# A change to a kernel

A Trainium2 kernel in Tile for eight cores. Each change is traced through the code before it is run; then its result is given, and at the end why.

## The inputs

From the reference program:

~~~python
kernel_name = 'mk_audio_tower_d1_tok_aud1d1024_r4_793f22'
~~~

The reference program's inputs, by name, type and shape, before any split over the cores:

~~~text
x: bfloat16 [16, 4000]
L0_tok_W_h: bfloat16 [512, 32]
L0_tok_b_h: bfloat16 [512]
L0_tok_W_o: bfloat16 [256, 512]
L0_tok_b_o: bfloat16 [256]
L0_tok_W_r: bfloat16 [256, 32]
L0_tok_b_r: bfloat16 [256]
L0_attn_W_dq: bfloat16 [256, 64]
L0_attn_W_uq: bfloat16 [64, 256]
L0_attn_W_dkv: bfloat16 [256, 64]
L0_attn_W_uk: bfloat16 [64, 256]
L0_attn_W_uv: bfloat16 [64, 256]
L0_attn_W_o: bfloat16 [256, 256]
L0_ffn_router_w: bfloat16 [256, 8]
L0_ffn_router_b: bfloat16 [8]
L0_ffn_w1: bfloat16 [8, 256, 1024]
L0_ffn_b1: bfloat16 [8, 1024]
L0_ffn_w2: bfloat16 [8, 1024, 256]
L0_ffn_b2: bfloat16 [8, 256]
~~~

## The kernel

This version passes the check below.

~~~python
import concourse.bass as bass
import concourse.tile as tile
from concourse import mybir
from concourse.replica_groups import get_cc_xor_peer_info
BF = mybir.dt.bfloat16
F32 = mybir.dt.float32
F16 = mybir.dt.float16
I32 = mybir.dt.int32
U32 = mybir.dt.uint32
U16 = mybir.dt.uint16
ACT = mybir.ActivationFunctionType
ALU = mybir.AluOpType
AX = mybir.AxisListType
ENG = mybir.EngineType
MESH = ("core_a", "core_b", "hbm")
NEG = -1.0e30
T = 125
def input_shard_spec():
    return {"x": (MESH, None)}
def kernel(tc, ins, outs):
    nc = tc.nc
    out = outs[0][:, :, :]
    W = {k.replace("L0_", ""): v[tuple(slice(None) for _ in v.shape)] for k, v in ins.items()}
    def after(later, earlier):
        tc.add_manual_dep(later.ins, earlier.ins.name,
                          mybir.DependencyInfo(mybir.DependencyClass.NoSync, mybir.DependencyReason.DATA),
                          reason="issue order")
        return later
    with tc.tile_pool(name="const", bufs=1) as cp, \
            tc.tile_pool(name="work", bufs=2) as wp, \
            tc.tile_pool(name="hid", bufs=4) as hp, \
            tc.tile_pool(name="big", bufs=2) as bp, \
            tc.tile_pool(name="ps", bufs=8, space=bass.MemoryType.PSUM) as pp:
        pid = nc.partition_id()
        xin = cp.tile([T, 4, 16], BF, name="xin")
        nc.sync.dma_start(out=xin[:], in_=W["x"].flatten().rearrange("(t p f) -> p t f", t=4, p=T))
        wh_n = cp.tile([128, 4, 32], BF, name="wh_n")
        nc.scalar.dma_start(out=wh_n[:], in_=W["tok_W_h"].rearrange("(i p) f -> p i f", p=128))
        whT = cp.tile([34, 512], BF, name="whT")
        nc.sync.dma_start(out=whT[32:33, :], in_=W["tok_b_h"].unsqueeze(0))
        wo_n = cp.tile([128, 2, 512], BF, name="wo_n")
        nc.scalar.dma_start(out=wo_n[:], in_=W["tok_W_o"].rearrange("(i p) f -> p i f", p=128))
        wr_n = cp.tile([128, 2, 32], BF, name="wr_n")
        nc.sync.dma_start(out=wr_n[:], in_=W["tok_W_r"].rearrange("(i p) f -> p i f", p=128))
        wrT = cp.tile([34, 256], BF, name="wrT")
        nc.sync.dma_start(out=wrT[32:33, :], in_=W["tok_b_o"].unsqueeze(0))
        nc.sync.dma_start(out=wrT[33:34, :], in_=W["tok_b_r"].unsqueeze(0))
        wd = cp.tile([128, 2, 128], BF, name="wd")
        nc.sync.dma_start(out=wd[:, :, 0:64], in_=W["attn_W_dq"].rearrange("(c p) f -> p c f", p=128))
        nc.sync.dma_start(out=wd[:, :, 64:128], in_=W["attn_W_dkv"].rearrange("(c p) f -> p c f", p=128))
        wu = cp.tile([128, 256], BF, name="wu")
        nc.sync.dma_start(out=wu[0:64, :], in_=W["attn_W_uq"])
        nc.sync.dma_start(out=wu[64:128, :], in_=W["attn_W_uk"])
        wv = cp.tile([128, 256], BF, name="wv")
        nc.sync.dma_start(out=wv[64:128, :], in_=W["attn_W_uv"])
        wo2 = cp.tile([128, 4, 256], BF, name="wo2")
        wo_src = W["attn_W_o"].rearrange("(g j d) f -> j d g f", g=4, j=4)
        wo2_fill = nc.vector.memset(wo2[:], 0.0)
        for j in range(4):
            nc.sync.dma_start(out=wo2[32 * j:32 * j + 16, :, :], in_=wo_src[j])
        rw = cp.tile([128, 2, 8], BF, name="rw")
        nc.sync.dma_start(out=rw[:], in_=W["ffn_router_w"].rearrange("(c p) f -> p c f", p=128))
        rb = cp.tile([128, 8], BF, name="rb")
        nc.sync.dma_start(out=rb[:], in_=W["ffn_router_b"].partition_broadcast(128))
        b1n = cp.tile([8, 1024], BF, name="b1n")
        nc.sync.dma_start(out=b1n[:], in_=W["ffn_b1"])
        b2r = cp.tile([128, 8, 256], BF, name="b2r")
        nc.sync.dma_start(out=b2r[:].rearrange("p e f -> p (e f)"), in_=W["ffn_b2"].flatten().partition_broadcast(128))
        w1 = cp.tile([128, 8, 2, 1024], BF, name="w1")
        w2 = cp.tile([128, 8, 8, 256], BF, name="w2")
        for e in range(8):
            nc.sync.dma_start(out=w1[:, e], in_=W["ffn_w1"][e].rearrange("(c p) f -> p c f", p=128))
            nc.sync.dma_start(out=w2[:, e], in_=W["ffn_w2"][e].rearrange("(c p) f -> p c f", p=128))
        filler = cp.tile([128, 500], BF, name="filler")
        nc.vector.memset(filler[:], 0.0)
        ident = cp.tile([128, 128], BF, name="ident")
        nc.gpsimd.memset(ident[:], 1.0)
        nc.gpsimd.affine_select(out=ident[:], in_=ident[:], pattern=[[-1, 128]], compare_op=ALU.is_equal,
                                fill=0.0, base=0, channel_multiplier=1)
        xcT = cp.tile([34, 500], BF, name="xcT")
        after(wo2_fill, nc.vector.memset(xcT[:], 1.0))
        maskS = cp.tile([T, T], BF, name="maskS")
        nc.vector.memset(maskS[:], 0.0)
        nc.gpsimd.affine_select(out=maskS[:], in_=maskS[:], pattern=[[-1, T]], compare_op=ALU.is_ge,
                                fill=NEG, base=0, channel_multiplier=1)
        maskT = cp.tile([T, T], BF, name="maskT")
        nc.vector.memset(maskT[:], 0.0)
        last_select = nc.gpsimd.affine_select(out=maskT[:], in_=maskT[:], pattern=[[1, T]], compare_op=ALU.is_ge,
                                              fill=NEG, base=0, channel_multiplier=-1)
        onecol = cp.tile([128, 4, 32], F32, name="onecol_src")
        nc.vector.memset(onecol[:], 0.0)
        nc.vector.memset(onecol[:, :, 16:17], 1.0)
        ones32 = cp.tile([T, 32], BF, name="ones32")
        nc.vector.memset(ones32[:], 1.0)
        epsc = cp.tile([128, 1], F32, name="epsc")
        nc.vector.memset(epsc[:], 1e-5)
        wuq = cp.tile([128, 4, 4, 32], BF, name="wuq")
        mpad = cp.tile([T, 4, 4, 128], BF, name="mpad")
        vpad = cp.tile([T, 4, 16, 32], BF, name="vpad")
        for t_ in (wuq, mpad, vpad):
            after(nc.gpsimd.memset(t_[:], 0.0), last_select)
        indic = cp.tile([128, 1], F32, name="indic")
        indb = cp.tile([128, 128], BF, name="indb")
        nc.vector.tensor_mul(indb[:], ident[:], onecol[:].rearrange("p a b -> p (a b)"))
        nc.vector.tensor_reduce(out=indic[:], in_=indb[:], axis=AX.X, op=ALU.add)
        def warm(n):
            fbank = bank([128, 512])
            for _ in range(n):
                nc.tensor.matmul(fbank[:, 0:500], lhsT=filler[:, 0:128], rhs=filler[:], start=True, stop=True)
        def bank(shape, dt=F32):
            return pp.tile(shape, dt, name="bank_b" if dt == BF else "bank_f", tag="bank")
        table_silu = nc.scalar.preload_act_table_set("silu_and_others")
        with tc.manual_schedule(engines={ENG.PE}):
            warm(7)
            pt = bank([128, 512], BF)
            for i in range(4):
                nc.tensor.transpose(pt[0:32, i * 128:(i + 1) * 128], wh_n[:, i, :], ident[:])
            nc.vector.tensor_copy(whT[0:32, :], pt[0:32, 0:512])
            pt = bank([128, 512], BF)
            for t in range(4):
                nc.tensor.transpose(pt[0:16, t * 128:t * 128 + T], xin[:, t, :], ident[0:T, 0:T])
            nc.vector.tensor_copy(xcT[0:16, :].rearrange("p (t q) -> p t q", t=4),
                                  pt[0:16, :].rearrange("p (t q) -> p t q", t=4)[:, :, 0:T])
            woT = cp.tile([128, 4, 256], BF, name="woT")
            for i in range(2):
                pt = bank([128, 512], BF)
                for c in range(4):
                    nc.tensor.transpose(pt[:, c * 128:(c + 1) * 128], wo_n[:, i, c * 128:(c + 1) * 128], ident[:])
                nc.vector.tensor_copy(woT[:, :, i * 128:(i + 1) * 128], pt[:].rearrange("p (c f) -> p c f", c=4))
            hidT = cp.tile([128, 4, 500], BF, name="hidT")
            for c in range(4):
                ph = bank([128, 512])
                nc.tensor.matmul(ph[:, 0:500], lhsT=whT[0:33, c * 128:(c + 1) * 128], rhs=xcT[0:33, :],
                                 start=True, stop=True)
                silu = after(nc.scalar.activation(hidT[:, c, :], ph[:, 0:500], ACT.Silu), table_silu)
                if c == 0:
                    pt = bank([128, 256], BF)
                    for i in range(2):
                        nc.tensor.transpose(pt[0:32, i * 128:(i + 1) * 128], wr_n[:, i, :], ident[:])
                    nc.vector.tensor_copy(wrT[0:32, :], pt[0:32, 0:256])
            nc.gpsimd.tensor_copy(wuq[:, :, :, 0:16], wu[:].rearrange("p (g j d) -> p g j d", g=4, j=4))
        table_exp = after(nc.scalar.preload_act_table_set("natural_log_exp_and_others"), silu)
        def act(dst, src, func=ACT.Identity, **kw):
            return after(nc.scalar.activation(dst, src, func, **kw), table_exp)
        hs = cp.tile([T, 4, 256], F32, name="hs")
        parts = [cp.tile([T, 2, 256], BF, name=f"part{n}") for n in range(2)]
        xn = cp.tile([T, 4, 256], BF, name="xn")
        x2n = cp.tile([T, 4, 256], BF, name="x2n")
        x2T = cp.tile([128, 500, 2], BF, name="x2T")
        xnT = [cp.tile([128, 2, 250], BF, name=f"xnT{b}") for b in range(2)]
        cT = [cp.tile([128, 250], BF, name=f"cT{b}") for b in range(2)]
        QT = [cp.tile([128, 4, 250], BF, name=f"QT{b}") for b in range(2)]
        KT = [cp.tile([128, 4, 250], BF, name=f"KT{b}") for b in range(2)]
        oTs = [cp.tile([128, 4, 250], BF, name=f"oT{b}") for b in range(2)]
        PTs = [(bp.tile([128, 4, 4, 250], BF, name="big")[0:T], cp.tile([T, 4, 4, T], BF, name=f"PT1_{b}")) for b in range(2)]
        mview = mpad[:].rearrange("p t g (j r) -> p t j g r", r=32)
        def normalise_rows(srcs, dst):
            return scale_rows(srcs, dst, *row_moments(srcs)[0:2])
        def row_moments(srcs):
            n = len(srcs)
            mv = wp.tile([T, 2, 2], F32, name="mv")
            for i, src in enumerate(srcs):
                st = wp.tile([T, 6], F32, name="st")
                nc.vector.bn_stats(st[:], src)
                aggr = nc.vector.bn_aggr(mv[:, i, :], st[:])
            rstd = wp.tile([T, 2], F32, name="rstd")
            act(rstd[:, 0:n], mv[:, 0:n, 1], ACT.Ln, bias=epsc[0:T, :])
            final = act(rstd[:, 0:n], rstd[:, 0:n], ACT.Exp, scale=-0.5)
            return mv, rstd, aggr, final
        def scale_rows(srcs, dst, mv, rstd):
            for i, src in enumerate(srcs):
                last = nc.vector.tensor_scalar(dst[:, i, :], src, mv[:, i, 0:1], rstd[:, i:i + 1], ALU.subtract, ALU.mult)
            return last
        def transpose_rows(src, dstT, n):
            pt = bank([128, 2, n, 128], BF)
            for i in range(n):
                for c in range(2):
                    nc.tensor.transpose(pt[:, c, i, 0:T], src[:, i, c * 128:(c + 1) * 128], ident[0:T, 0:T])
            act(dstT.rearrange("p c (i q) -> p c i q", i=n), pt[:, :, :, 0:T])
        phs = []
        def tokens():
            phs.extend(bank([T, 256]) for _ in range(4))
            def part(c, ts):
                for t in ts:
                    if c < 0:
                        nc.tensor.matmul(phs[t][:], lhsT=xcT[0:34, t * T:(t + 1) * T], rhs=wrT[0:34, :], start=True, stop=False)
                    else:
                        nc.tensor.matmul(phs[t][:], lhsT=hidT[:, c, t * T:(t + 1) * T], rhs=woT[:, c, :], start=False, stop=(c == 3))
            for c, ts in [(-1, range(4))] + [(c, (0, 1)) for c in range(3)] + [(0, (2,)), (3, (0, 1)), (0, (3,))] + [(c, (2, 3)) for c in range(1, 4)]:
                part(c, ts)
            for b in range(2):
                normal = normalise_rows([phs[2 * b + i][:] for i in range(2)], xn[:, 2 * b:2 * b + 2, :])
            return normal
        def keep_tokens(b, behind):
            for t in range(2 * b, 2 * b + 2):
                after(act(hs[:, t, :], phs[t][:]), behind)
            if b == 1:
                nc.gpsimd.tensor_copy(parts[0][:], hs[:, 2:4])
                nc.gpsimd.tensor_sub(parts[1][:], hs[:, 2:4], parts[0][:])
        def project(b):
            transpose_rows(xn[:, 2 * b:2 * b + 2, :], xnT[b][:], 2)
            yield
            pc = bank([128, 250])
            for c in range(2):
                nc.tensor.matmul(pc[:], lhsT=wd[:, c, :], rhs=xnT[b][:, c, :], start=(c == 0), stop=(c == 1))
            keep_tokens(b, act(cT[b][:], pc[:]))
            yield
            for a in range(2):
                pq, pk = bank([128, 512]), bank([128, 512])
                for p_, r in ((pq, slice(0, 64)), (pk, slice(64, 128))):
                    for g in (2 * a, 2 * a + 1):
                        nc.tensor.matmul(p_[:, (g % 2) * 250:(g % 2) * 250 + 250],
                                         lhsT=wuq[r, g].rearrange("p j d -> p (j d)"), rhs=cT[b][r, :],
                                         start=True, stop=True)
                qd, kd = (t_[b][:, 2 * a:2 * a + 2, :].rearrange("p g q -> p (g q)") for t_ in (QT, KT))
                if b == 0:
                    nc.vector.tensor_copy(qd, pq[:, 0:500])
                else:
                    act(qd, pq[:, 0:500])
                act(kd, pk[:, 0:500], bias=indic[:])
                yield
        def values(b):
            for t in range(2 * b, 2 * b + 2):
                pv = bank([T, 256])
                nc.tensor.matmul(pv[:], lhsT=cT[b][64:128, (t % 2) * T:(t % 2 + 1) * T], rhs=wv[64:128, :], start=True, stop=True)
                act(vpad[:, t, :, 0:16], pv[:].rearrange("p (h d) -> p h d", h=16))
        def scores(gs, jp, n, moff, mask, lhs, rhs, ps):
            ps += [bank([T, 512]) for _ in range(2)]
            for jj in range(2):
                dst = ps[jj][:, 0:500].rearrange("p (g k) -> p g k", k=n)
                nc.tensor.matmul(dst[:, :, moff:moff + T], lhsT=ident[0:T, 0:T],
                                 rhs=mask[:].unsqueeze(1).to_broadcast([T, len(gs), T]),
                                 start=True, stop=False, skip_group_check=True)
            yield False
            for gi, g in enumerate(gs):
                for jj in range(2):
                    j = jp * 2 + jj
                    nc.tensor.matmul(ps[jj][:, gi * n:(gi + 1) * n], lhsT=lhs(j, g), rhs=rhs(j, g),
                                     start=False, stop=True, skip_group_check=True)
                if g != gs[-1]:
                    yield False
            ps[:] = [p[:, 0:500].rearrange("p (g k) -> p g k", k=n) for p in ps]
        def units(*gens):
            gens = list(gens)
            while gens:
                gens = [g_ for g_ in gens if not next(g_)]
        A, G01, G23 = [0, 1, 2, 3], [0, 1], [2, 3]
        def max_units(b, jp):
            for qt, gs in ((1, G01), (0, A), (1, G23)) if b == 0 else ((0, A), (1, G01), (1, G23)):
                t, nk = 2 * b + qt, (T if qt == 0 else 250)
                ps = []
                yield from scores(gs, jp, nk, nk - T, maskS,
                                  lambda j, g: QT[b][32 * j:32 * j + 32, g, qt * T:(qt + 1) * T],
                                  lambda j, g: KT[b][32 * j:32 * j + 32, g, 0:nk], ps)
                for jj in range(2):
                    nc.vector.tensor_reduce(out=mview[:, t, 2 * jp + jj, gs[0]:gs[-1] + 1, 16], in_=ps[jj],
                                            axis=AX.X, op=ALU.max, negate=True)
                yield True
        def put_max(b, qt, gs):
            t, g0, g1 = 2 * b + qt, gs[0], gs[-1] + 1
            pm = bank([128, 4, T])
            for g in gs:
                nc.tensor.matmul(pm[:, g, :], lhsT=mpad[:, t, g, :], rhs=ident[0:T, 0:T], start=True, stop=True)
            qsl = QT[b][:, g0:g1, qt * T:(qt + 1) * T]
            return nc.vector.tensor_add(qsl, qsl, pm[:, g0:g1, :])
        def prob_units(b, jp):
            for kt, gs in ((0, G01), (0, G23), (1, A)):
                nq, q0 = (250, 0) if kt == 0 else (T, T)
                ps = []
                yield from scores(gs, jp, nq, 0, maskT,
                                  lambda j, g: KT[b][32 * j:32 * j + 32, g, kt * T:(kt + 1) * T],
                                  lambda j, g: QT[b][32 * j:32 * j + 32, g, q0:q0 + nq], ps)
                for jj in range(2):
                    act(PTs[b][kt][:, gs[0]:gs[-1] + 1, 2 * jp + jj, :], ps[jj], ACT.Exp, scale=0.25)
                yield True
        OS = {}
        def weigh(b, a, kt):
            if kt == 0:
                OS[b, a] = ([bank([128, 512]) for _ in range(2)], {})
            os_, first = OS[b, a]
            for s in (1, 0):
                for g in range(2):
                    c0 = g * 250 + (125 if kt else 0)
                    nq = T if kt else 250
                    for j in range(4):
                        i = nc.tensor.matmul(os_[s][32 * j:32 * j + 32, c0:c0 + nq],
                                             lhsT=vpad[:, 2 * b + kt, 8 * a + 4 * g + j, :] if s == 0 else ones32[:],
                                             rhs=PTs[b][kt][:, 2 * a + g, j, :], start=(s, j) not in first, stop=True,
                                             skip_group_check=True, tile_position=(0, 32 * j))
                        if (s, j) in first:
                            after(i, first[s, j])
                        else:
                            first[s, j] = i
        def divide(b, a, q0=0, q1=250, behind=None):
            o_, r_ = (p[:, 0:500].rearrange("p (g q) -> p g q", g=2)[:, :, q0:q1] for p in OS[b, a][0])
            rs = wp.tile([128, 2, 250], F32, name="rs")
            if behind is not None:
                after(nc.vector.reciprocal(rs[:], r_), behind)
            else:
                act(rs[:, :, q0:q1], r_, ACT.Ln)
                act(rs[:, :, q0:q1], rs[:, :, q0:q1], ACT.Exp, scale=-1.0)
            nc.vector.tensor_mul(oTs[b][:, 2 * a:2 * a + 2, q0:q1], o_, rs[:, :, q0:q1])
        def weigh_tile(b, h):
            OS[b, h] = [bank([128, 512]) for _ in range(2)]
            for s in (1, 0):
                for g in range(4):
                    for kt in range(h + 1):
                        for j in range(4):
                            i = nc.tensor.matmul(OS[b, h][s][32 * j:32 * j + 32, g * T:(g + 1) * T],
                                                 lhsT=vpad[:, 2 * b + kt, 4 * g + j, :] if s == 0 else ones32[:],
                                                 rhs=PTs[b][kt][:, g, j, (h - kt) * T:(h - kt + 1) * T], start=(g + kt == 0), stop=(kt == h),
                                                 skip_group_check=True, tile_position=(0, 32 * j))
                            if g + kt == 0:
                                first[j] = i
                            elif kt == 0:
                                after(i, first[j])
        first = {}
        def divide_tile(b, h):
            o_, r_ = (p[:, 0:500] for p in OS[b, h])
            rs = wp.tile([128, 2, 250], F32, name="rs")[:].rearrange("p g q -> p (g q)")
            act(rs, r_, ACT.Ln)
            act(rs, rs, ACT.Exp, scale=-1.0)
            nc.vector.tensor_mul(oTs[b][:, :, h * T:(h + 1) * T], *(v.rearrange("p (g q) -> p g q", g=4) for v in (o_, rs)))
        prs = {}
        def residual(t):
            prs[t] = bank([T, 256])
            for n in range(2):
                nc.tensor.matmul(prs[t][:], lhsT=ident[0:T, 0:T], rhs=parts[n][:, t % 2, :], start=(n == 0), stop=False, skip_group_check=True)
        moments = {}
        def out_proj(ts):
            for t in ts:
                summed = t in prs
                pr = prs[t] if summed else bank([T, 256])
                for g in range(4):
                    nc.tensor.matmul(pr[:], lhsT=oTs[t // 2][:, g, t % 2 * T:(t % 2 + 1) * T], rhs=wo2[:, g, :],
                                     start=(g == 0 and not summed), stop=(g == 3), skip_group_check=True)
                if not summed:
                    nc.vector.tensor_add(hs[:, t, :], hs[:, t, :], pr[:])
            if summed:
                moments[t] = row_moments([prs[t][:]])
            else:
                normalise_rows([hs[:, t, :] for t in ts], x2n[:, ts[0]:ts[-1] + 1, :])
        def scale_sum(t):
            return scale_rows([prs[t][:]], x2n[:, t:t + 1, :], *moments[t][0:2])
        def keep_sum(t):
            after(act(hs[:, t, :], prs[t][:]), moments[3][3])
        def norm2(ts):
            transpose_rows(x2n[:, ts[0]:ts[-1] + 1, :], x2T[:, ts[0] * T:(ts[-1] + 1) * T, :].rearrange("p q c -> p c q"), len(ts))
        lg = cp.tile([T, 4, 8], F32, name="lg")
        top = cp.tile([T, 4, 8], F32, name="top")
        topi = cp.tile([T, 4, 8], U32, name="topi")
        topf = cp.tile([T, 4, 2], F32, name="topf")
        pick = cp.tile([T, 4, 2, 8], F32, name="pick")
        both = cp.tile([T, 4, 8], BF, name="both")
        ex = cp.tile([T, 4, 10], F32, name="ex")
        last_exp = []
        picked = []
        def iota(shape, pattern, cm, dt, name, base=0):
            t_ = cp.tile(shape, dt, name=name)
            after(nc.gpsimd.iota(t_[:], pattern, base=base, channel_multiplier=cm, allow_small_or_imprecise_dtypes=True), last_select)
            return t_
        def route(ts):
            n_t, sl = len(ts), slice(ts[0], ts[-1] + 1)
            early = nc.gpsimd if ts[0] == 0 else nc.vector
            pl = bank([T, n_t, 8])
            for i, t in enumerate(ts):
                for c in range(2):
                    nc.tensor.matmul(pl[:, i, :], lhsT=x2T[:, t * T:(t + 1) * T, c], rhs=rw[:, c, :], start=(c == 0), stop=(c == 1))
            nc.vector.tensor_add(lg[:, sl, :], pl[:], rb[0:T, :].unsqueeze(1).to_broadcast([T, n_t, 8]))
            for t in ts:
                nc.vector.max(top[:, t, :], lg[:, t, :])
            for t in ts:
                nc.vector.max_index(topi[:, t, :], top[:, t, :], lg[:, t, :])
            nc.vector.tensor_copy(topf[:, sl, :], topi[:, sl, 0:2])
            nc.vector.tensor_tensor(pick[:, sl], iota8[:].unsqueeze(1).unsqueeze(1).to_broadcast([T, n_t, 2, 8]),
                                    topf[:, sl, :].unsqueeze(3).to_broadcast([T, n_t, 2, 8]), ALU.is_equal)
            picked.append(nc.vector.tensor_add(both[:, sl, :], pick[:, sl, 0, :], pick[:, sl, 1, :]))
            yield
            pr = bank([T, n_t, 8])
            nc.tensor.matmul(pr[:], lhsT=tri[:], rhs=both[:, sl, :], start=True, stop=False, skip_group_check=True)
            prev = [(t, slice(0, n_t), n_t) for t in range(ts[0])] + [(ts[0], slice(1, 2), 1)] * (n_t - 1)
            for n, (t, cols, w) in enumerate(prev):
                nc.tensor.matmul(pr[:, cols, :], lhsT=ones[:], rhs=both[:, t, :].unsqueeze(1).to_broadcast([T, w, 8]),
                                 start=False, stop=(n == len(prev) - 1), skip_group_check=True)
            place01 = wp.tile([T, n_t, 2], F32, name=f"place01_{n_t}")
            nc.vector.scalar_tensor_tensor(place01[:], both[:, sl, 0:2], -1000.0, pr[:, :, 0:2], ALU.mult, ALU.add)
            for i in range(n_t):
                early.tensor_scalar(hot01[:, 0, ts[0] + i, :], iota128m[:], place01[:, i, 0:1], None, ALU.is_equal)
            prod = wp.tile([T, n_t, 2, 8], F32, name=f"prod{n_t}")
            nc.vector.tensor_mul(prod[:], pick[:, sl], pr[:].unsqueeze(2).to_broadcast([T, n_t, 2, 8]))
            nc.vector.tensor_reduce(out=rank[:, 2 * ts[0]:2 * ts[-1] + 2], in_=prod[:].rearrange("p t k e -> p (t k) e"), axis=AX.X, op=ALU.add)
            if ts[0] == 0:
                yield
            for n in range(2 * ts[0], 2 * ts[-1] + 2):
                after(nc.vector.tensor_scalar(spot[:, n, :], iota128[:], rank[:, n:n + 1], None, ALU.is_equal), picked[-1])
            for i in range(n_t):
                nc.gpsimd.tensor_scalar(hot01[:, 1, ts[0] + i, :], iota128m[:], place01[:, i, 1:2], None, ALU.is_equal)
            nc.gpsimd.tensor_mul(ptok[:, sl], pick[:, sl], tokoff[:, sl].unsqueeze(2).unsqueeze(3).to_broadcast([T, n_t, 2, 8]))
            nc.vector.tensor_sub(ex[:, sl, 0:8], lg[:, sl, :], top[:, sl, 0:1].to_broadcast([T, n_t, 8]))
            nc.vector.tensor_sub(ex[:, sl, 8:10], top[:, sl, 0:2], top[:, sl, 0:1].to_broadcast([T, n_t, 2]))
            last_exp.append(act(ex[:, sl, :], ex[:, sl, :], ACT.Exp))
            yield
        NX = 7
        NT = 8 + NX
        rank = cp.tile([T, 8], F32, name="rank")
        spot = cp.tile([T, 8, 128], F16, name="spot")
        ptok = cp.tile([T, 4, 2, 8], F16, name="ptok")
        pgate = cp.tile([T, 4, 2, 8], F16, name="pgate")
        gate2 = cp.tile([T, 4, 2], F32, name="gate2")
        tok16 = [cp.tile([128, 8, 8], F16, name=f"tok16_{i}") for i in range(2)]
        slot_tok = [cp.tile([128, 8], F32, name=f"slot_tok{i}") for i in range(2)]
        slot_gate = [cp.tile([128, 8], F32, name=f"slot_gate{i}") for i in range(2)]
        idx = [cp.tile([128, 8, 8], U16, name=f"idx{i}") for i in range(2)]
        NF = NT - 2
        te = cp.tile([1, 9], I32, name="te")
        b1s = cp.tile([128, 8, 8], F32, name="b1s")
        b1x = cp.tile([128, 8, 8], F32, name="b1x")
        xspot = cp.tile([T, 8, 128], F16, name="xspot")
        xcols = cp.tile([T, 8, 16], F16, name="xcols")
        hot01 = cp.tile([T, 2, 4, 128], BF, name="hot01")
        acc = []
        def place(i, spots, cols, n_cols):
            pt = bank([128, n_cols])
            for n in range(8):
                nc.tensor.matmul(pt[:], lhsT=spots[:, n, :], rhs=cols(n), start=(n == 0), stop=(n == 7))
            nc.vector.tensor_mul(tok16[i][:], block[:].unsqueeze(2).to_broadcast([128, 8, 8]),
                                 pt[:, 0:8].unsqueeze(1).to_broadcast([128, 8, 8]))
            yield
            pi = bank([128, 8, 8])
            nc.tensor.matmul(pi[:].rearrange("p c s -> p (c s)"), lhsT=fold[:].rearrange("p r l -> p (r l)"),
                             rhs=tok16[i][:].rearrange("p c s -> p (c s)"), start=True, stop=True)
            nc.vector.tensor_copy(idx[i][:], pi[:].rearrange("p c s -> p s c"))
            nc.vector.tensor_copy(slot_tok[i][:], pt[:, 0:8])
            if n_cols > 8:
                nc.vector.tensor_copy(slot_gate[i][:], pt[:, 8:16])
        def place_gates(i, spots, gates):
            pt = bank([128, 8])
            for n in range(8):
                nc.tensor.matmul(pt[:], lhsT=spots[:, n, :], rhs=gates(n), start=(n == 0), stop=(n == 7))
            nc.vector.tensor_copy(slot_gate[i][:], pt[:])
        def bias_columns(dst, pick_e):
            pb = bank([128, 8, 8])
            for f in range(8):
                nc.tensor.matmul(pb[:, f, :], lhsT=b1n[:, f * 128:(f + 1) * 128], rhs=pick_e, start=True, stop=True)
            nc.vector.tensor_copy(dst[:], pb[:])
        def gates():
            den = wp.tile([T, 4], F32, name="den")
            nc.vector.tensor_reduce(out=den[:], in_=ex[:, :, 0:8], axis=AX.X, op=ALU.add)
            nc.vector.reciprocal(den[:], den[:])
            nc.vector.tensor_mul(gate2[:], ex[:, :, 8:10], den[:].unsqueeze(2).to_broadcast([T, 4, 2]))
            nc.vector.tensor_mul(pgate[:], pick[:], gate2[:].unsqueeze(3).to_broadcast([T, 4, 2, 8]))
            place_gates(0, spot, lambda n: pgate[:, n // 2, n % 2, :])
        def overflow():
            pn = bank([8, 1])
            for t in range(4):
                nc.tensor.matmul(pn[:], lhsT=both[:, t, :], rhs=ones[:, 0:1], start=(t == 0), stop=(t == 3))
            over = wp.tile([8, 3], F32, name="over")
            nc.vector.tensor_scalar(over[:], thr[:], pn[:], None, ALU.is_lt)
            more = wp.tile([8, 1], F32, name="more")
            nc.vector.tensor_reduce(out=more[:], in_=over[:], axis=AX.X, op=ALU.add)
            ub = wp.tile([8, 8], BF, name="ub")
            nc.vector.tensor_scalar(ub[:], upper[:], more[:], None, ALU.mult)
            yield
            pstart = bank([T, 8])
            nc.tensor.matmul(pstart[:], lhsT=ones[0:8, :], rhs=ub[:], start=True, stop=True)
            pse = bank([8, 1])
            nc.tensor.matmul(pse[:], lhsT=ub[:], rhs=ones[0:8, 0:1], start=True, stop=True)
            starts = wp.tile([8, 2], F32, name="starts")
            nc.vector.tensor_copy(starts[:, 0:1], pse[:])
            nc.vector.tensor_add(starts[:, 1:2], starts[:, 0:1], more[:])
            lt = wp.tile([8, 8], F32, name="lt")
            nc.vector.tensor_scalar(lt[:], iota8e[:], starts[:, 1:2], None, ALU.is_lt)
            ohe = wp.tile([8, 8], BF, name="ohe")
            nc.vector.scalar_tensor_tensor(ohe[:], iota8e[:], starts[:, 0:1], lt[:], ALU.is_ge, ALU.mult)
            yield
            pe_ = bank([1, 9])
            nc.tensor.matmul(pe_[:, 0:8], lhsT=evec[:], rhs=ohe[:], start=True, stop=True)
            nc.tensor.matmul(pe_[:, 8:9], lhsT=ones[0:8, 0:1], rhs=ohe[:, NF - 8:NF - 7], start=True, stop=True)
            nc.vector.tensor_copy(te[:], pe_[:])
            bias_columns(b1x, ohe[:])
            prod = wp.tile([T, 8, 8], F32, name="prodx")
            nc.vector.tensor_mul(prod[:].rearrange("p (t k) e -> p t k e", k=2), pick[:],
                                 pstart[:].unsqueeze(1).unsqueeze(1).to_broadcast([T, 4, 2, 8]))
            tile_of = wp.tile([T, 8], F32, name="tile_of")
            nc.vector.tensor_reduce(out=tile_of[:], in_=prod[:], axis=AX.X, op=ALU.add)
            q = wp.tile([T, 3, 8], F32, name="q")
            for i in range(3):
                nc.vector.tensor_scalar(q[:, i, :], rank[:], 128.0 * (i + 1), None, ALU.is_ge)
            q12 = wp.tile([T, 8], F32, name="q12")
            nc.vector.tensor_add(q12[:], q[:, 1, :], q[:, 2, :])
            nc.vector.tensor_add(tile_of[:], tile_of[:], q12[:])
            nc.vector.tensor_add(q12[:], q12[:], q[:, 0, :])
            spare = wp.tile([T, 8], F32, name="spare")
            nc.vector.scalar_tensor_tensor(spare[:], q12[:], -128.0, rank[:], ALU.mult, ALU.add)
            low = wp.tile([T, 8], F32, name="low")
            nc.vector.tensor_scalar(low[:], q[:, 0, :], -1000.0, 1000.0, ALU.mult, ALU.add)
            nc.vector.tensor_add(spare[:], spare[:], low[:])
            yield
            for n in range(4):
                nc.vector.tensor_scalar(xspot[:, n, :], iota128[:], spare[:, n:n + 1], None, ALU.is_equal)
            yield
            for n in range(4, 8):
                nc.vector.tensor_scalar(xspot[:, n, :], iota128[:], spare[:, n:n + 1], None, ALU.is_equal)
            tile_hot = wp.tile([T, 8, 8], F16, name="tile_hot")
            nc.vector.tensor_tensor(tile_hot[:], iota8[:].unsqueeze(1).to_broadcast([T, 8, 8]),
                                    tile_of[:].unsqueeze(2).to_broadcast([T, 8, 8]), ALU.is_equal)
            nc.vector.tensor_mul(xcols[:, :, 0:8].rearrange("p (t k) e -> p t k e", k=2), tile_hot[:].rearrange("p (t k) e -> p t k e", k=2),
                                 tokoff[:].unsqueeze(2).unsqueeze(3).to_broadcast([T, 4, 2, 8]))
            nc.vector.tensor_mul(xcols[:, :, 8:16], tile_hot[:], gate2[:].rearrange("p t k -> p (t k)").unsqueeze(2).to_broadcast([T, 8, 8]))
            yield
            yield from place(1, xspot, lambda n: xcols[:, n, :], 16)
        hTs, ybs, sels, xgs, regs = {}, {}, {}, {}, {}
        def fetch(s):
            xgs[s] = cp.tile([128, 128, 2], BF, name=f"xg{s}")
            nc.gpsimd.indirect_copy(xgs[s][:], x2T[:], idx[s // 8][:, s % 8, :], i_know_this_is_slow=True)
        def load_dve(s):
            return nc.vector.value_load(te[0:1, s - 8:s - 7], min_val=0, max_val=7)
        def fetch01(e):
            px = bank([128, 2, 128])
            for c in range(2):
                for t in range(4):
                    nc.tensor.matmul(px[:, c, :], lhsT=x2n[:, t, c * 128:(c + 1) * 128], rhs=hot01[:, e, t, :],
                                     start=(t == 0), stop=(t == 3))
            xgs[e] = cp.tile([128, 128, 2], BF, name=f"xg{e}")
            act(xgs[e][:].rearrange("p s c -> p c s"), px[:])
        def up(s, table):
            if s >= 8:
                regs[s] = nc.tensor.value_load(te[0:1, s - 8:s - 7], min_val=0, max_val=7)
                w1x = bp.tile([128, 4, 4, 250], BF, name="big")[:].rearrange("p a b c -> p (a b c)")[:, 0:2048].rearrange("p (c f) -> p c f", c=2)
                nc.vector.tensor_copy(w1x.rearrange("p c f -> p (c f)"), w1[:, bass.ds(load_dve(s), 1), :, :].rearrange("p o c f -> p (o c f)"))
            hT = hp.tile([128, 8, 128], BF, name="hT")
            for half in range(2):
                ph = bank([128, 4, 128])
                for fi in range(4):
                    f = half * 4 + fi
                    for c in range(2):
                        cols = slice(f * 128, (f + 1) * 128)
                        nc.tensor.matmul(ph[:, fi, :],
                                         lhsT=w1[:, s, c, cols] if s < 8 else w1x[:, c, cols],
                                         rhs=xgs[s][:, :, c], start=(c == 0), stop=(c == 1))
                for fi in range(4):
                    f = half * 4 + fi
                    bias = b1s[:, f, s:s + 1] if s < 8 else b1x[:, f, s - 8:s - 7]
                    after(nc.scalar.activation(hT[:, f, :], ph[:, fi, :], ACT.Gelu, bias=bias), table)
            hTs[s] = hT
        def down(s):
            py = bank([128, 256])
            for f in range(8):
                nc.tensor.matmul(py[:], lhsT=hTs[s][:, f, :],
                                 rhs=w2[:, s, f, :] if s < 8 else
                                 w2[:, bass.ds(regs[s], 1), f, :].rearrange("p o f -> p (o f)"), start=(f == 0), stop=(f == 7))
            ybs[s] = hp.tile([128, 256], BF, name="yb")
            b2 = b2r[:, s, :] if s < 8 else b2r[:, bass.ds(load_dve(s), 1), :].rearrange("p o f -> p (o f)")
            nc.vector.tensor_add(ybs[s][:], py[:], b2)
        def select(s):
            sels[s] = hp.tile([128, 500], F16, name="sel")
            i, j = s // 8, s % 8
            t0 = 0 if s < 8 else T
            nc.vector.tensor_scalar(sels[s][:, t0:], iota1000[:, t0:], slot_tok[i][:, j:j + 1], slot_gate[i][:, j:j + 1], ALU.is_equal, ALU.mult)
        def spread(s):
            if s not in sels:
                select(s)
            sel = sels[s]
            for t in range(0 if s < 8 else 1, 4):
                nc.tensor.matmul(acc[t // 2][:, t % 2, :], lhsT=sel[:, t * T:(t + 1) * T], rhs=ybs[s][:], start=(s == 0 and t % 2 == 0),
                                 stop=(s == (7 if t == 0 else NF - 1)), skip_group_check=True)
        def experts():
            table_gelu = after(nc.scalar.preload_act_table_set("gelu_and_others"), last_exp[-1])
            fetch01(0)
            first = place(0, spot, lambda n: ptok[:, n // 2, n % 2, :], 8)
            next(first)
            fetch01(1)
            beyond = overflow()
            up(0, table_gelu)
            next(first, None)
            fetch(2)
            next(beyond)
            up(1, table_gelu)
            gates()
            acc.extend(bank([T, 2, 256]) for _ in range(2))
            next(beyond)
            for s in range(8):
                expert_step(s, table_gelu)
                if s < 5:
                    next(beyond, None)
                if s == 4:
                    for s_ in range(8, NF):
                        fetch(s_)
            return table_gelu
        def expert_step(s, table):
            down(s)
            if s + 3 < 8:
                fetch(s + 3)
            if s + 2 < NF:
                up(s + 2, table)
            spread(s)
        all_ = cp.tile([T, 4, 8, 256], BF, name="every")
        every = [all_[:, t] for t in range(4)]
        def send(cc, pieces):
            for t in dict.fromkeys(p[1] for p in pieces):
                nc.vector.tensor_add(every[t][:, 0, :], hs[:, t, :], acc[t // 2][:, t % 2, :])
            for arm in tc.SwitchCoreId([ENG.Pool]):
                base = arm.logical - arm.logical % 8
                routes = {r: get_cc_xor_peer_info(base + r, r, node_id_4=arm.node_id_4) for r in range(1, 8)}
                r = arm.logical % 8
                if r == 0 and pieces[0][0] == 0:
                    cc.wait_entry_barrier(synchronizes=[])
                for n, t, lo, hi in pieces:
                    if r:
                        cc.remote_dma(every[t][lo:hi, r, :], every[t][lo:hi, 0, :], remote_sem=cc.sems[n], pid=routes[r].peer_pid,
                                      routing_id=routes[r].peer_routing_id, dma_engine_mask=routes[r].peer_dma_mask)
                    else:
                        cc.wait_inc(cc.sems[n], sum(v.peer_dma_mask.bit_count() for v in routes.values()),
                                    acquire=[every[t][lo:hi, 1:8, :]])
        with tc.manual_schedule(engines={ENG.PE}):
            normal = tokens()
            tri = cp.tile([T, T], BF, name="tri")
            ones = cp.tile([T, T], BF, name="ones")
            upper = cp.tile([8, 8], F32, name="upper")
            for t_, v in ((tri, 1.0), (ones, 1.0), (upper, 1.0)):
                after(nc.gpsimd.memset(t_[:], v), last_select)
            for t_, n in ((tri, T), (upper, 8)):
                nc.gpsimd.affine_select(out=t_[:], in_=t_[:], pattern=[[1, n]], compare_op=ALU.is_ge,
                                        fill=0.0, base=-1, channel_multiplier=-1)
            iota8 = iota([T, 8], [[1, 8]], 0, F32, "iota8")
            iota128 = iota([T, 128], [[1, 128]], 0, F16, "iota128")
            iota128m = iota([T, 128], [[1, 128]], 0, F16, "iota128m", base=-1000)
            tokoff = iota([T, 4], [[2 * T, 4]], 2, F32, "tokoff")
            fold = cp.tile([128, 8, 16], F16, name="fold")
            block = cp.tile([128, 8], F16, name="block")
            chosen = cp.tile([128, 8, 16], F16, name="chosen")
            after(nc.gpsimd.memset(chosen[:], 1.0), last_select)
            nc.gpsimd.affine_select(out=chosen[:], in_=chosen[:], pattern=[[-16, 8], [-1, 16]], compare_op=ALU.is_equal,
                                    fill=0.0, base=0, channel_multiplier=1)
            iota8e = iota([8, 8], [[1, 8]], 0, F32, "iota8e")
            iota1000 = iota([128, 500], [[2, 500]], 0, F16, "iota1000")
            thr = iota([8, 3], [[128, 3]], 0, F32, "thr", base=128)
            evec = iota([8, 1], [[0, 1]], 1, BF, "evec")
            warm(7)
            x0, x1 = project(0), project(1)
            for _ in range(2):
                next(x0)
                warm(2)
            (m0, m0_), (m1, m1_) = ([max_units(b, jp) for jp in range(2)] for b in range(2))
            (p0_, p0), (p1, p1_) = ([prob_units(b, jp) for jp in range(2)] for b in range(2))
            with nc.allow_low_precision("zeros and a one"):
                for half in (4, 2, 1):
                    lanes = cp.tile([128, half, 16], F16, name=f"lanes{half}")
                    src = chosen if half == 4 else lanes_
                    nc.gpsimd.tensor_add(lanes[:], src[:, 0:half], src[:, half:2 * half])
                    lanes_ = lanes
                for half in (8, 4, 2, 1):
                    dst = cp.tile([128, 8, half], F16, name=f"blocks{half}") if half > 1 else block[:].unsqueeze(2)
                    src = chosen if half == 8 else blocks
                    nc.gpsimd.tensor_add(dst if half == 1 else dst[:], src[:, :, 0:half], src[:, :, half:2 * half])
                    blocks = dst
            nc.gpsimd.tensor_copy(fold[:], lanes_[:].to_broadcast([128, 8, 16]))
            next(x0)
            warm(2)
            units(m0)
            next(x0)
            warm(1)
            units(m0_)
            next(x1)
            units(m0)
            next(x1)
            units(m0_)
            next(x1)
            put_max(0, 1, G01)
            units(m0)
            next(x1)
            put_max(0, 0, A)
            units(m0_, p0_)
            units(m1, p0)
            put_max(0, 1, G23)
            units(m1_, p0_)
            units(m1, p0)
            put_max(1, 0, A)
            units(m1_, p0_)
            values(0)
            units(m1, p0)
            put_max(1, 1, G01)
            units(m1_, p1)
            weigh(0, 0, 0)
            weigh(0, 0, 1)
            divide(0, 0)
            values(1)
            units(p1_)
            weigh(0, 1, 0)
            weigh(0, 1, 1)
            divide(0, 1, behind=put_max(1, 1, G23))
            warm(1)
            units(p1, p1_)
            warm(1)
            units(p1, p1_)
            weigh_tile(1, 0)
            divide_tile(1, 0)
            out_proj([0, 1])
            weigh_tile(1, 1)
            divide_tile(1, 1)
            residual(2)
            out_proj([2])
            residual(3)
            norm2([0, 1])
            warm(1)
            out_proj([3])
            after(scale_sum(2), moments[3][2])
            scale_sum(3)
            warm(1)
            r0, r1 = route([0, 1]), route([2, 3])
            next(r0)
            warm(3)
            norm2([2])
            bias_columns(b1s, ident[0:8, 0:8])
            warm(1)
            norm2([3])
            for t in (2, 3):
                keep_sum(t)
            warm(2)
            next(r0)
            next(r1)
            warm(6)
            next(r0)
            next(r1)
            warm(1)
            table_gelu = experts()
        many = nc.values_load(te[0:1, 8:9], min_val=0, max_val=1)
        ov = out.flatten().rearrange("(r t p d) -> t p r d", r=8, t=4, p=T)
        last = [(2 * t - 1 + i, t, *((0, 64), (64, T))[i]) for t in range(1, 4) for i in range(2)]
        with tc.collective(replica_groups=[list(range(8))], shared_outs=[e_[:, 1:8, :] for e_ in every], sems=7) as cc:
            send(cc, [(0, 0, 0, T)])
            with tc.manual_schedule(engines={ENG.PE}):
                for s in range(8, NF - 2):
                    expert_step(s, table_gelu)
                down(NF - 2)
                for s in (NF - 2, NF - 1):
                    select(s)
                down(NF - 1)
                spread(NF - 2)
            with tc.If(many > 0):
                with tc.manual_schedule(engines={ENG.PE}):
                    for s in range(NF, NT):
                        fetch(s)
                        up(s, table_gelu)
                    for step in (down, spread):
                        for s in range(NF, NT):
                            step(s)
            with tc.manual_schedule(engines={ENG.PE}):
                spread(NF - 1)
            send(cc, last)
        with tc.If(pid == 0):
            nc.sync.dma_start(out=ov[0], in_=every[0])
            nc.scalar.dma_start(out=ov[1:4, :, 0].rearrange("t p d -> p t d"), in_=all_[:, 1:4, 0, :])
            for n, t, lo, hi in last:
                (nc.sync if n % 2 == 1 else nc.scalar).dma_start(out=ov[t][lo:hi, 1:8], in_=every[t][lo:hi, 1:8, :])
~~~

## The check

Each version is built for the chip and then run in the instruction-level simulator with its race detector on. The run must end, and the outputs must be finite and agree with the reference within bounds. A version can fail by a data race, a semaphore race, a deadlock, NaN or inf, wrong values, a read of memory that it has not written, or a refusal by the build. The simulator fills memory that was never written with NaN and refuses most reads of bytes that still belong to an earlier tile. Tile gives a tile its slot at its first write; tiles of one tag take their slots in the order in which the code first writes them, while other ready work may be reordered; a deadlock over slots is found when the kernel is built. The race detector takes semaphore waits and drains, with what follows from them, as order. Queue order serves between TensorE's matmuls and transposes, except in the row-tile case below; on another engine it does not order a compute instruction's write after an earlier compute instruction's read, whatever the distance. It also counts as data races, when nothing orders them, two engines on one PSUM bank and 32-partition quadrant, reads included; two matmuls from different row tiles of one tiling mode into one bank and quadrant; and two Pool instructions in which different Q7 cores both read or both write the same 16 partitions, the cores being counted from each operand's start partition. A wait on an engine's compute instruction covers its earlier compute instructions. Most reads of SBUF or PSUM bytes last written under another tensor's name are refused, padding included.

## Change 1, to the kernel above

~~~diff
--- before.py
+++ after.py
@@ -28,7 +28,7 @@
         return later
     with tc.tile_pool(name="const", bufs=1) as cp, \
             tc.tile_pool(name="work", bufs=2) as wp, \
-            tc.tile_pool(name="hid", bufs=4) as hp, \
+            tc.tile_pool(name="hid", bufs=5) as hp, \
             tc.tile_pool(name="big", bufs=2) as bp, \
             tc.tile_pool(name="ps", bufs=8, space=bass.MemoryType.PSUM) as pp:
         pid = nc.partition_id()
@@ -411,7 +411,7 @@
         slot_tok = [cp.tile([128, 8], F32, name=f"slot_tok{i}") for i in range(2)]
         slot_gate = [cp.tile([128, 8], F32, name=f"slot_gate{i}") for i in range(2)]
         idx = [cp.tile([128, 8, 8], U16, name=f"idx{i}") for i in range(2)]
-        NF = NT - 2
+        NF = NT - 3
         te = cp.tile([1, 9], I32, name="te")
         b1s = cp.tile([128, 8, 8], F32, name="b1s")
         b1x = cp.tile([128, 8, 8], F32, name="b1x")
@@ -667,9 +667,9 @@
             units(m0_)
             next(x1)
             put_max(0, 1, G01)
-            units(m0)
             next(x1)
             put_max(0, 0, A)
+            units(m0)
             units(m0_, p0_)
             units(m1, p0)
             put_max(0, 1, G23)
~~~

### Trace

1. The hunks, in order.
   - `hp` goes from `bufs=4` to `bufs=5`: one more slot each for tags `hT`, `yb` and `sel`.
   - `NF = NT - 3` gives 12, where it was 13 (NT = 15). It touches `te[8]`, the extra fetches, the pipeline trips, the `If` body and the stop flags.
   - The third `units(m0)` moves below `next(x1)` and `put_max(0, 0, A)`: bank tag order, `QT[0]`, `mpad`.

2. Space for the fifth slot. One set is hT 2048 + yb 512 + sel 1000 padded to 1024 = 3584 B. Running sum per partition, padded to 32 B:
   - cp from `xin` through `indb`: 92352 (w1 and w2 are 32768 each).
   - woT through oTs: 33472, giving 125824. PT1: 8000, giving 133824. big: 16000, giving 149824.
   - Routing tiles: 8832, giving 158656. `every`: 16384, giving 175040. Fifteen `xg`: 7680, giving 182720.
   - Iotas, masks and folds: 3232, giving 185952. wp: 2 × 3104, giving 192160.
   - hp: 5 × 3584 = 17920, giving 210080.

   The Trainium skill's SBUF page gives about 208 KiB usable. That leaves about 2,700 B; any scratch taken by the collective is not printed.

3. Does the overflow flag still name the right tile? `rhs=ohe[:, NF - 8:NF - 7]` is now column 4, the extra tile for s = 12. `ohe` marks i with starts ≤ i < starts + more, so used extra tiles are contiguous from 0. The flag is 1 exactly when tile s = 12 is used, and the branch runs `range(NF, NT)` = 12, 13, 14. Every used tile is covered, and the flag stays within `max_val=1`.

4. Pipeline trips. In `experts`, s = 0 makes up(2) and s = 7 makes up(9). At s = 4 the seventh `next(beyond, None)` finishes `place(1, ...)`, which writes `idx[1]`, then `fetch` runs for 8 to 11. Afterwards `range(8, NF - 2)` is 8, 9: step 8 makes up(10), step 9 makes up(11), since `s + 2 < NF` holds for 11. Then come down(10), select 10 and 11, down(11), spread(10). Each down finds its hT, each up its xg, and `regs[11]` is loaded before down(11).

5. Can the branch, now three tiles, run out of slots? Ups 12, 13, 14 come first: three hT live of five. Downs add yb 12 to 14 beside yb[11], which `spread(NF - 1)` reads after the branch: four of five. sel[11] plus three new sels are also four of five. `big` has two slots, so w1x of 14 waits for the matmuls of up(12), which precede it in PE order. Banks: acc holds two of eight; each up takes two that the Gelu activations free, each down one that the add frees. No cycle forms. Three PE registers for `regs` are live, one more than before; the Trainium skill does not say a register limit.

6. Accumulation. `start` is set only at s = 0 for t % 2 == 0; extras add for t ≥ 1. `stop=(... NF - 1)` is on spread(11), still last after the branch. Each s from 0 to 11 is spread once, and 12 to 14 only inside the branch. With the branch skipped, those tiles are empty.

7. The moved unit. m0's three units are (1,G01), (0,A), (1,G23), so the moved one reads `QT[0]` groups 2 and 3, columns 125:250. Does the earlier `put_max(0, 0, A)` change these? It adds to `QT[0][:, 0:4, 0:125]`; `put_max(0, 1, G01)` adds to groups 0 and 1 only. The scores are still unshifted.

8. Does that put_max read maxima written so far? It reads `mpad[:, 0, g, :]`, from the (0,A) units of m0 and m0_, both issued earlier. The moved unit writes t = 1, groups 2 and 3, read first by `put_max(0, 1, G23)`, still later. `p0_` begins with kt 0, G01, whose queries have both shifts. `x1` still gets four nexts before `units(m1, ...)`.

9. Bank order there is now pm, pq, pk, pm, then two score banks. Every earlier bank but those of `warm`, which nothing reads, is drained by an add, copy, activation or reduce that depends on no later matmul, so the PE order cannot block.

10. Weighing. The riskiest new access is sel[11] and yb[11] kept across a three-tile branch; `bufs=5` covers it with one slot spare. The tight point is the about 2,700 B of space left. The forecast is a pass, with a build refusal for space as the main residual doubt.

Verdict before the run: it passes the check (chance of passing: 87 in 100).

### Result

The version passed the check.

## Why change 1 passed

A near version deadlocked:

~~~text
concourse.bass_interp.DeadlockException: Deadlock detected!
Tile yb_2669 (needed by I-2461, BassTileConditionalBlock from kernel.py::740) is waiting for a slot of tag 'yb' (without tag= or offset=, a tile's tag is its name) of pool 'hid' (bufs=4); only 1 of that tag's slots is held (by yb_2446), but this control-flow block can't start until as many are free as its body uses.
If the tiles on a line above must be live at the same time, raise bufs= for their tag or give some of them another tag.
Core 0, ins I-2763, InstMatmult from kernel.py::565 deadlocked waiting for instruction I-2757, InstMatmult from kernel.py::565 to start in instruction I-2763
[cut]
~~~

From that version to this one:

~~~diff
--- before.py
+++ after.py
@@ -29,5 +29,5 @@
     with tc.tile_pool(name="const", bufs=1) as cp, \
             tc.tile_pool(name="work", bufs=2) as wp, \
-            tc.tile_pool(name="hid", bufs=4) as hp, \
+            tc.tile_pool(name="hid", bufs=5) as hp, \
             tc.tile_pool(name="big", bufs=2) as bp, \
             tc.tile_pool(name="ps", bufs=8, space=bass.MemoryType.PSUM) as pp:
@@ -412,5 +412,5 @@
         slot_gate = [cp.tile([128, 8], F32, name=f"slot_gate{i}") for i in range(2)]
         idx = [cp.tile([128, 8, 8], U16, name=f"idx{i}") for i in range(2)]
-        NF = NT - 4
+        NF = NT - 3
         te = cp.tile([1, 9], I32, name="te")
         b1s = cp.tile([128, 8, 8], F32, name="b1s")
~~~

The fragile place is `with tc.If(many > 0)`. `spread(NF - 1)` follows the block and reads `ybs[NF - 1]` and `sels[NF - 1]`, both made before it, so each holds a slot of its `hp` tag throughout. Inside, `for step in (down, spread)` runs every `down` before any `spread`, so all the block's `yb` tiles are live together.

The deciding rule comes from the message: the block "can't start until as many are free as its body uses". In the near version `NF = NT - 4` gives 11. The body makes yb for s = 11 to 14, four tiles, with `bufs=4`. One slot is held by `yb_2446`; by the code this is yb[10], the only yb made before the block and read after it, so only three are free. The holder's last reader, `spread(10)`, stands after the block: a cycle.

Here `NF = NT - 3` gives 12 and the body makes three tiles, s = 12 to 14. With `bufs=5` and one slot held, four are free. `sel` counts the same way. By that rule either edit alone would fit: 1 + 3 = 4 of four, or 1 + 4 = 5 of five (not run). The earlier passing kernel needed 1 + 2 = 3 of four.

On a chip. No chip run of this version is shown, and a pass in the simulator leaves that open.

The trace in hindsight. The forecast was right. Step 5 decided it: three body tiles beside yb[11] and sel[11] make four of five. It counted tiles live at once; the message's start condition, three slots free before the block begins, gives the same verdict, with four free. Recounted, step 2 stands: 210080 B used, about 2,700 B left under about 212,800 B. The result settles its doubt about unprinted scratch of the collective, since the build found space, and step 5's doubt about a register limit for three live `regs`. The moved `units(m0)` of steps 7 to 9 also held in the run. Step 2's scratch and step 5's register limit rested on facts not printed.

To carry over. When more tiles move into a conditional block, count per tag the slots its body uses (at most `bufs`) plus those held across it by tiles that the body does not use and that are read after the block, and compare the sum with `bufs`.
